# A change to a kernel

A Trainium2 kernel in raw Bass. Each change is traced through the code before it is run; then its result is given, and at the end why.

## The inputs

From the reference program:

~~~python
kernel_name = 'mk_macaron_d1_jaxref_r4_24a286'
~~~

The reference program's inputs, by name, type and shape:

~~~text
L0_attn_x: float32 [2, 2048, 256]
L0_attn_Wq: float32 [256, 256]
L0_attn_bq: float32 [256]
L0_attn_Wk: float32 [256, 256]
L0_attn_bk: float32 [256]
L0_attn_Wv: float32 [256, 256]
L0_attn_bv: float32 [256]
L0_attn_Wo: float32 [256, 256]
L0_attn_bo: float32 [256]
L0_ffn_gate_w: float32 [16, 256]
L0_ffn_Wg: float32 [16, 512, 256]
L0_ffn_Wu: float32 [16, 512, 256]
L0_ffn_Wd: float32 [16, 256, 512]
L0_ffn_Ws_g: float32 [512, 256]
L0_ffn_Ws_u: float32 [512, 256]
L0_ffn_Ws_d: float32 [256, 512]
~~~

## The kernel

This version passes the check below. Parts that the changes do not touch are left out, as marked.

~~~python
from contextlib import ExitStack
import numpy as np
B, S, D = 2, 2048, 256
N = B * S
P = 128
NT = N // P
TPB = S // P
NQ = NT // 4
E, F = 16, 512
CAP = S * 2 // E
H, HD = 16, 16
VW = HD + 1
DC = D // P
FC = F // P
ROW = D + E
WQ = 16
EPS = 1e-5
SAFE_NORMS = 14000.0
XQ_AT = 100 * 1024
EARLY = 2
# ... lines 21 to 27 stand in the diff
NBITS = 30
ROWS_RING = 4
def by_quad_of(a):
    return a.rearrange("(q t p) d -> q p t d", t=4, p=P)
def nc_at(nc):
# ... lines 33 to 35 left out
        self.sem, self.by, self.base, self.total = sem, by, 0, 0
# ... lines 37 to 39 left out
    def done(self, ins):
        self.part(ins, self.by)
# ... lines 42 to 44 left out
    def at(self, n):
        return self.sem, self.base + int(n * self.by)
    def wait(self, eng, n):
        if n > 0:
            eng.wait_ge(*self.at(n))
# ... lines 50 to 52 left out
        self.at = {n: k for k, n in enumerate(names)}
# ... lines 54 to 58 left out
    def wait(self, eng, name, i, d=0):
        v = self.value(name, i, d)
        if isinstance(v, int) and v <= 0:
            return
        eng.wait_ge(self.sem, v)
    def done(self, ins, name):
        assert self.names[self.next] == name, (self.names[self.next], name)
        self.next = (self.next + 1) % self.K
        ins.then_inc(self.sem, 1)
# ... lines 68 to 87 left out
        self.mode, self.S, self.V, self.P, self.free = None, 0, 0, 0, 0
        self.exps, self.scored, self.valued, self.masked = [], [], [], []
        self.ended, self.begin = {}, None
        self.before, self.step = None, None
# ... lines 92 to 96 left out
        o.mode, o.S, o.V, o.P, o.free = self.mode, self.S, self.V, self.P, self.free
        o.exps, o.scored, o.valued, o.masked = list(self.exps), list(self.scored), list(self.valued), list(self.masked)
        o.ended = dict(self.ended)
        o.before, o.step = self, step
# ... lines 101 to 107 left out
        self.ring, self.source, self.share, self.mask_of, self.masks, self.frees = ring, source, share, mask_of, masks, frees
# ... lines 109 to 124 left out
        u, at = o.S, o.pe
# ... lines 126 to 142 left out
        at = max(o.pe, o.exps[self.source[i]] + self.FREED)
# ... lines 144 to 170 left out
        n.pe, n.mode, n.P, n.free = max(o.pe + self.DRAIN, o.bank[j % 2]) + self.PIECE, "P", k + 1, w
# ... lines 172 to 223 left out
class Program:
# ... lines 225 to 235 left out
        self.table = dram("token_table", [N, ROW])
        self.qk = [dram(n, [B * H * 2 * HD, S]) for n in ("q_rows", "k_rows")]
        self.shift = dram("shift", [B * H, 2, S])
    def counter(self, name, by=1):
# ... lines 240 to 243 left out
        at = self.nc.sbuf_base + -self.nc.sbuf_base % 32
# ... lines 245 to 269 left out
    def load_constants(self, st):
        nc, ALU = self.nc, self.ALU
        self.ident = st.sb("ident", [P, P])
# ... lines 273 to 299 left out
        with self.scope() as t, nc.Block() as blk:
            raw, gate = t.sb("raw", [P, 2 * P]), t.sb("gate_raw", [P, DC, E])
            s_in, s_id, s_gate, s_cast = self.own.sem("in"), self.own.sem("ident_in"), self.own.sem("gate_in"), self.own.sem("cast")
            @blk.sync
            def _(sp):
# ... lines 305 to 307 left out
                sp.dma_start(self.ident[:, :], self.ins["c_ident"]).then_inc(s_id, 16)
                sp.dma_start(raw[:, :], self.ins["c_masks"]).then_inc(s_in, 16)
# ... lines 310 to 316 left out
            def _(dve):
# ... lines 318 to 321 left out
                for k, m in enumerate((self.tri, self.ones)):
                    dve.tensor_copy(m[:, :], raw[:, k * P:(k + 1) * P])
# ... lines 324 to 330 left out
                for tt in range(TPB):
                    dve.tensor_scalar(self.token_of[:, tt, :], self.place.to_broadcast([P, E]), float(tt * P), None, ALU.add)
# ... lines 333 to 336 left out
    def ffn(self, x, out, first=0, ready=0, lead=False):
        nc, ALU, ACT, AX, bass = self.nc, self.ALU, self.ACT, self.AX, self.bass
        f32, f32r, bf16 = self.f32, self.f32r, self.bf16
        J, NI, W = NQ, NQ + E, 4 * P
        KN = 6
        with self.scope() as t, nc.Block() as blk:
# ... lines 343 to 347 left out
            raw = [t.sb("raw_g", [P, DC, F]), t.sb("raw_u", [P, DC, F])]
            columns_at = [region(f"columns{h}", 32 * KB) for h in range(2)]
            raw.append(t.sb("raw_d", [P, FC, D]))
# ... lines 351 to 353 left out
            XT = [columns_at[h]("XT", [P, J, DC, W], f32r) for h in range(2)]
            wts = [weights_at[k]("wts", [P, 6, DC * F], f32r) for k in range(2)]
            xn_all = weights_at[0]("xn", [P, KN, 4, D], f32)
            hT = [hidden_at(f"hT{h}", [P, 2, FC, W], f32r, 16 * KB * h) for h in range(2)]
            xq_all = hidden_at("xq", [P, J, 4, D], f32)
            gl, hf = t.sb("gl", [P, 2, W]), t.sb("hf", [P, 2, W])
            eo = t.sb("eo", [P, 2, 4, D])
# ... lines 361 to 366 left out
            std, rstd, shift = (t.sb(n_, [P, 2, 4]) for n_ in ("std", "rstd", "shift"))
# ... lines 368 to 371 left out
            pD = t.ps("pD", [P, 2, 2, D])
# ... lines 373 to 375 left out
                           for k, o in ((0, 0), (0, NT * E), (1, 0)))
            lgT = spare[:, 1, NT * E:NT * E + W]
            pL = lambda b: pD[:, b, :, :].rearrange("p r d -> p (r d)")
            by_tile = lambda b: (pX, pC)[b][:, :].rearrange("p (t h e) -> p t e h", h=2, e=E)
            pT = lambda q, c: pGU[:, 2 * (q % 2) + c, :]
# ... lines 381 to 387 stand in the diff
            def xn(q):
# ... lines 389 to 394 stand in the diff
            column = lambda s: s if s < J else s % 2
            sig = self.counter
            s_x = [sig(f"x{q}", 16) for q in range(J)]
            s_raw = [sig(f"raw{w}", 16) for w in range(3)]
            s_stored = [sig(f"stored{k}", 16) for k in range(KN)]
# ... lines 400 to 404 left out
            s_lg, s_lgT = sig("pe_lg"), sig("act_lgT")
            s_LT, s_L, s_turned, s_T, s_G, s_U, s_D, s_tot, s_rpe = (sig("pe_" + n_) for n_ in
                ("LT", "L", "rows", "T", "G", "U", "D", "tot", "route"))
            s_std, s_xn, s_xh, s_ex, s_gelu, s_hh, s_wh = (sig("act_" + n_) for n_ in
                ("std", "xn", "xh", "ex", "gelu", "hh", "wh"))
# ... lines 410 to 416 stand in the diff
            search = {at: n for n, at in enumerate(hooks[:NBITS])}
            TE = TPB * E
            G = P // WQ
            NG = E // G
            FAR, ROUND = 4096.0, float(3 << 22)
# ... lines 422 to 447 left out
            def grouped(v, mask):
                with nc.allow_low_precision(reason="counts up to four"):
                    link(v, v.tensor_reduce(in_group[:, :, :, :].rearrange("p b g e -> p (b g) e"),
                                            mask[:, :, :, :].rearrange("p b (g r) e -> p (b g) e r", r=TG), AX.X, ALU.add))
            def thresholds(v):
                s_go.done(v.tensor_scalar(diag[:, :], self.pick, best[:, :].bitcast(f32), None, ALU.mult))
# ... lines 454 to 463 left out
            def needed(v):
                v.wait_ge(*s_rpe.at(2))
                s_go.done(v.tensor_scalar(need[:, :, :], by_expert, -1.0, float(CAP), ALU.mult, ALU.add))
            def select(v):
# ... lines 468 to 472 left out
                link(v, v.tensor_tensor(flat(fits), flat(fits), flat(eq), ALU.mult))
                link(v, v.tensor_tensor(flat(sel), flat(fits), flat(gt), ALU.add))
                grouped(v, sel)
                s_go.bump(v)
            def slots(v):
                v.wait_ge(*s_rpe.at(4))
                link(v, v.scalar_tensor_tensor(rank, flat(sel), -FAR, pC[:, :], ALU.mult, ALU.add))
                link(v, v.tensor_scalar(rank, rank, FAR - 1.0, None, ALU.add))
                link(v, v.tensor_scalar(quot, rank, 1.0 / WQ, 0.5 / WQ - 0.5, ALU.mult, ALU.add))
            def digits(v):
                link(v, v.tensor_scalar(quot, quot, ROUND, None, ALU.add))
# ... lines 484 to 501 left out
            def columns_of(v, b):
# ... lines 503 to 505 left out
                cols = own[:, b, :, :, :].rearrange("p n w g -> p (n w) g")
# ... lines 507 to 509 left out
            def rows_of(v):
                v.wait_ge(*s_rpe.at(7))
                link(v, v.tensor_tensor(mine, pC[:, :].rearrange("p (c w g) -> p c w g", w=8, g=G),
                                        self.own_column.unsqueeze(1).unsqueeze(3).to_broadcast([P, B * NG * 2, 8, G]), ALU.mult))
                link(v, v.tensor_reduce(found[:, :, :, :, :].rearrange("p b n h g -> p (b n h) g"),
                                        mine.rearrange("p c w g -> p c g w"), AX.X, ALU.add))
                for b in range(B):
                    m = v.tensor_scalar(idx[:, :, b, :].rearrange("p (n g) h -> p n h g", g=G), found[:, b, :, :, :],
                                        float(b * S), None, ALU.add)
                s_idx.done(m)
# ... lines 520 to 562 left out
            tv, xv, ov = quads(self.table[:, 0:D]), quads(x), quads(out)
            shared_src = [self.ins[n_].rearrange("(c p) f -> p c f", p=P) for n_ in ("WsgT", "WsuT", "WsdT")]
            expert_src = [self.ins[n_].rearrange("e (c p) f -> e p c f", p=P) for n_ in ("WgT", "WuT", "WdT")]
            def split_hi(a, k, w):
                s_wh.done(a.activation(weight(k, w, 0), raw[w][:, :, :], ACT.Copy))
            def split_lo(eng, k, w, by):
                by.done(eng.tensor_tensor(weight(k, w, 1), raw[w][:, :, :], weight(k, w, 0).bitcast(f32), ALU.subtract))
            @blk.sync
            def _(sp):
                def load_x(q):
                    s_x[q].done(sp.dma_start(xq(q), xv[q]))
                def load_weight(e, w):
                    s_wl.wait(sp, 3 * (e - 1) + w + 1)
                    s_raw[w].done(sp.dma_start(raw[w][:, :, :], expert_src[w][e]))
# ... lines 577 to 579 left out
                for q in range(J):
                    if q >= first and not ready:
                        load_x(q)
                for w in range(3):
                    s_raw[w].done(sp.dma_start(raw[w][:, :, :], shared_src[w]))
                if ready:
                    for k in range(4):
                        self.s_out[k].wait(sp, 2)
# ... lines 588 to 590 left out
                for w in range(3):
                    s_wls.wait(sp, w + 1)
                    s_raw[w].done(sp.dma_start(raw[w][:, :, :], expert_src[w][0]))
                with nc.allow_non_contiguous_dma(reason="64-byte rows"):
                    for b in range(B):
                        for j in range(4):
                            s_scores.part(sp.dma_start(self.table[:, D:ROW].rearrange("(b j t p) e -> b j p t e", b=B, t=4, p=P)[b][j],
# ... lines 598 to 618 left out
            def _(t_):
                def turn_x(q):
                    if q >= ready:
                        t_.wait_ge(*s_xn.at(q - ready + 1))
                    elif q < AHEAD:
                        t_.wait_ge(*self.s_ahead.at(q + 1))
                    else:
                        t_.wait_ge(*self.s_norm.at(q + 1))
                    s_xh.wait(t_, 2 * (q - 1))
# ... lines 628 to 634 stand in the diff
                    b, r = q // 4, q % 4
                    for c in range(DC):
                        for h in range(2):
                            m = t_.matmul(pL(b), self.gate[:, c, (3 - r) * 2 * E:(3 - r) * 2 * E + P], XT[h][:, q, c, :],
                                          start=(r, c, h) == (0, 0, 0), stop=(r, c, h) == (3, DC - 1, 1))
                    s_L.done(m)
                def turn_logits(b):
                    t_.wait_ge(*s_lgT.at(b + 1))
                    for j in range(4):
                        m = t_.transpose((pX, pC)[b][:, j * P:(j + 1) * P], lgT[:, j * P:(j + 1) * P], self.ident[:, :])
# ... lines 645 to 653 left out
                def gu(s, f, hook={}):
                    i = s - 1
                    n, k, col = 4 * i + f, slot(i), column(i)
                    if f == 0:
                        s_xl.wait(t_, 2 * max(i + 1, J))
                        if i < J:
                            t_.wait_ge(*s_wls.at(2))
                        else:
                            s_wl.wait(t_, 3 * (i - J) + 2)
                    for w, (ps, user, by) in enumerate(((pG, s_gelu, s_G), (pU, s_mul, s_U))):
                        user.wait(t_, n - 1)
                        for c in range(DC):
                            cols = slice(f * P, (f + 1) * P)
                            m = self.product3(t_, ps(f % 2), weight(k, w, 0)[:, c, cols], weight(k, w, 1)[:, c, cols],
                                              XT[0][:, col, c, :], XT[1][:, col, c, :], c == 0, c == DC - 1)
                            if c == DC - 1:
# ... lines 670 to 672 left out
                def rows_down(d, q, c, to):
                    k = slot(d)
                    rows_ = slice(q * P, (q + 1) * P)
                    return self.product3(t_, to, hT[0][:, d % 2, c, rows_], hT[1][:, d % 2, c, rows_],
                                         weight(k, 2, 0)[:, c, :], weight(k, 2, 1)[:, c, :], c == 0, c == FC - 1)
                def down(s, h, hook={}):
                    d = s - 2
                    if h == 0:
                        t_.wait_ge(*s_hl.at(4 * (d + 1)))
                        if d < J:
                            t_.wait_ge(*s_wls.at(3))
# ... lines 684 to 707 left out
                def turn(item, c):
                    if c == 0:
                        s_rows[item % 2].wait(t_, (item - J) // 2 + 1)
                    if item > J:
                        s_xl.wait(t_, 2 * (item - 1) + c + 1)
# ... lines 713 to 762 left out
            def _(a):
                def deviation(q):
                    n = q - ready
                    a.wait_ge(*s_mv.at(n + 1))
                    s_rstd.wait(a, n - 1)
                    s_std.done(a.activation(std[:, n % 2, :], mv[:, n % 2, :, 1], ACT.Sqrt, bias=self.eps[:, :]))
                def normalize(q):
                    n = q - ready
                    a.wait_ge(*s_shift.at(n + 1))
                    if ready:
                        s_LT.wait(a, ring(q) + 1 if ring(q) < AHEAD else 0)
                    elif q >= KN:
                        s_stored[q % KN].wait(a, 1)
                        s_LT.wait(a, q - KN + 1)
                    for j in range(4):
                        m = a.activation(xn(q)[:, j, :], xq(q)[:, j, :], ACT.Identity, bias=shift[:, n % 2, j:j + 1],
                                         scale=rstd[:, n % 2, j:j + 1])
                    s_xn.done(m)
                def columns(q):
                    a.wait_ge(*s_LT.at(q + 1))
                    for c in range(DC):
                        s_xh.done(a.activation(XT[0][:, q, c, :], pT(q, c), ACT.Copy))
                def gathered(item):
                    s_U.wait(a, 4 * (item - 1))
                    for c in range(DC):
                        s_T.wait(a, 2 * (item - J) + c + 1)
                        s_xh.done(a.activation(XT[0][:, column(item), c, :], turned(c), ACT.Copy))
# ... lines 790 to 793 left out
                def exps(b):
                    a.wait_ge(*s_dif.at(b + 1))
                    tiles = slice(b * TPB, (b + 1) * TPB)
# ... lines 797 to 807 left out
                def split(item, w):
                    s_raw[w].wait(a, item - J + 2)
                    if item == J:
                        a.wait_ge(*s_LT.at(J))
                        for k in range(KN):
                            s_stored[k].wait(a, kept[k])
                    elif w < 2:
                        s_U.wait(a, 4 * (item - 1))
                    else:
# ... lines 817 to 832 stand in the diff
                else:
                    deviation(0)
                    for q in range(J + 1):
                        if q < J:
                            normalize(q)
                        if q + 1 < J:
                            deviation(q + 1)
                        if q >= 1:
                            columns(q - 1)
# ... lines 842 to 849 left out
                a.wait_ge(*s_xn.at(J - ready))
# ... lines 851 to 865 left out
                if lead:
# ... lines 867 to 869 left out
                    s_wh.done(a.activation(self.lead_w[0][:, :, :], self.qkv_raw[:, :, :], ACT.Copy))
# ... lines 871 to 873 left out
            def _(v):
                def statistics(q):
                    n = q - ready
                    if not ready:
                        v.wait_ge(*s_x[q].at(1))
                    s_mv.wait(v, n - 1)
                    for j in range(4):
                        m = v.bn_stats(st6[:, n % 2, j, :], xq(q)[:, j, :])
                    s_st6.done(m)
                    v.wait_ge(*s_st6.at(n + 1))
                    s_std.wait(v, n - 1)
                    s_shift.wait(v, n - 1)
                    self.settle(v)
                    for j in range(4):
                        m = v.bn_aggr(mv[:, n % 2, j, :], st6[:, n % 2, j, :])
                    s_mv.done(m)
                def scale(q):
                    n = q - ready
                    v.wait_ge(*s_std.at(n + 1))
                    s_xn.wait(v, n - 1)
                    s_rstd.done(v.reciprocal(rstd[:, n % 2, :], std[:, n % 2, :]))
                    v.wait_ge(*s_rstd.at(n + 1))
                    s_shift.done(v.scalar_tensor_tensor(shift[:, n % 2, :], mv[:, n % 2, :, 0], -1.0, rstd[:, n % 2, :],
                                                        ALU.mult, ALU.mult))
                def low_columns(q):
                    for c in range(DC):
                        v.wait_ge(*s_xh.at(2 * q + c + 1))
                        s_xl.done(v.tensor_tensor(XT[1][:, q, c, :], pT(q, c), XT[0][:, q, c, :].bitcast(f32), ALU.subtract))
# ... lines 902 to 908 left out
                def softmax_out(b):
# ... lines 910 to 915 left out
                    s_soft.done(v.tensor_tensor(scores[:, :, b, :, :], ex[:, ts, :].rearrange("p (t j) e -> p j t e", j=4), total, ALU.mult))
                def decide(n):
                    v.wait_ge(*s_tot.at(n + 1))
                    link(v, v.scalar_tensor_tensor(drop[:, :], pC[:, 0:1], float(CAP), self.powers[:, n:n + 1], ALU.is_lt, ALU.mult))
# ... lines 920 to 923 left out
                def side(s, h):
                    n = search.get((s, h))
                    if n is not None:
# ... lines 927 to 930 left out
                        with nc.allow_low_precision(reason="counts up to 512"):
                            s_cnt.done(v.tensor_scalar(ge[:, :], rows[:, :, :].rearrange("p j k -> p (j k)"), cand[:, :].bitcast(f32),
                                                       None, ALU.is_ge, ALU.add, accum_out=cnt[:, :]))
# ... lines 934 to 939 left out
                def mul(s, f):
# ... lines 941 to 945 left out
                    s_mul.done(v.tensor_tensor(hf[:, f % 2, :], gl[:, f % 2, :], pU(f % 2), ALU.mult))
# ... lines 947 to 950 left out
                def gathered(item):
                    for c in range(DC):
                        v.wait_ge(*s_xh.at(2 * item + c + 1))
                        s_xl.done(v.tensor_tensor(XT[1][:, column(item), c, :], turned(c),
                                                  XT[0][:, column(item), c, :].bitcast(f32), ALU.subtract))
                def evacuate(s, h):
# ... lines 957 to 966 left out
                    for r in range(2):
                        q = 2 * h + r
                        if d < J:
                            m = v.scalar_tensor_tensor(eo[:, k, q, :], pD[:, h, r, :], 0.5, eo[:, k, q, :], ALU.mult, ALU.add)
                        else:
                            m = v.tensor_scalar(eo[:, k, q, :], pD[:, h, r, :], wt[:, k, q:q + 1], 0.5, ALU.mult, ALU.mult)
                    s_ev.done(m)
                def evacuate_last(d):
# ... lines 975 to 977 left out
                    for q in range(4):
                        v.wait_ge(*s_Dq.at(q + 1))
                        s_evq.done(v.tensor_scalar(eo[:, k, q, :], own_bank(q), wt[:, k, q:q + 1], 0.5,
                                                   ALU.mult, ALU.mult))
                def gate_weights(item):
                    s_ev.wait(v, 2 * (item - 1))
# ... lines 984 to 1006 stand in the diff
                            statistics(q)
                        if q >= 3:
                            low_columns(q - 3)
                        if q < J:
                            scale(q)
# ... lines 1012 to 1080 left out
                if lead:
                    self.counter("proj_w", 16).wait(v, 2)
                    s_wh.wait(v, 3 * (E + 1) + 1)
# ... lines 1084 to 1099 left out
                    s_shift.done(v.scalar_tensor_tensor(self.lead[:, 1, :], mv[:, J % 2, :, 0], -1.0, self.lead[:, 0, :],
                                                        ALU.mult, ALU.mult))
                    s_shift.wait(v, J + 1)
            @blk.gpsimd
            def _(g):
                def gather(item):
                    k, e = item % 2, item - J
# ... lines 1107 to 1111 left out
                    for q in range(4):
                        s_rows[k].part(g.indirect_dma_start(xr[:, k, q, :], None, self.table[:, :],
                                                            bass.IndirectOffsetOnAxis(rows_[:, q:q + 1], 0)), 16)
                def scatter(item):
                    k, e = item % 2, item - J
# ... lines 1117 to 1122 left out
                    for q in range(4):
                        if item == NI - 1:
                            g.wait_ge(*s_evq.at(q + 1))
                            self.settle(g)
                        elif q % 2 == 0:
                            g.wait_ge(*s_ev.at(2 * item + q // 2 + 1))
                            self.settle(g)
                        sent = g.indirect_dma_start(out, bass.IndirectOffsetOnAxis(rows_[:, q:q + 1], 0), eo[:, k, q, :],
                                                    None, compute_op=ALU.add)
                        if item == NI - 1 and q < 2:
                            s_so[q].done(sent)
                        else:
                            s_sc[k].part(sent, 16)
# ... lines 1136 to 1152 stand in the diff
                    s_stored[ring(q)].done(g.dma_start(tv[q], xn(q)))
# ... lines 1154 to 1160 stand in the diff
                    if d == J - 3:
                        g.wait_ge(*s_idx.at(1))
                        g.wait_ge(*s_scores.at(1))
                        for k in range(KN):
                            s_stored[k].wait(g, kept[k])
# ... lines 1166 to 1174 left out
    def projections(self, st, x):
        nc, ALU, ACT, bass, AX = self.nc, self.ALU, self.ACT, self.bass, self.AX
        f32, f32r, bf16, sig = self.f32, self.f32r, self.bf16, self.counter
        J, W, KS = NQ, 4 * P, ROWS_RING
        with self.scope() as t, nc.Block() as blk:
# ... lines 1180 to 1183 left out
            xq_ring = t.sb("xq", [P, 2, 4, D])
            xq = lambda q: xq_ring[:, q % 3 - 1, :, :] if q > 1 and q % 3 else self.lead_x[q % 3][:, :, :]
            xn = t.sb("xn", [P, 2, 4, D])
            st6, mv = t.sb("st6", [P, 2, 4, 6]), t.sb("mv", [P, 2, 4, 2])
            std, rstd, shift = (t.sb(n_, [P, 2, 4]) for n_ in ("std", "rstd", "shift"))
            rstd_of = lambda q: rstd[:, q % 2, :] if q else self.lead[:, 0, :]
            shift_of = lambda q: shift[:, q % 2, :] if q else self.lead[:, 1, :]
            xT = [self.sk_at(f"xT{h}", [P, 2, DC, W], f32r, (16 + 8 * h) * 1024) for h in range(2)]
# ... lines 1192 to 1200 left out
            pX = t.ps("pX", [P, DC, W])
            pQ = t.ps("pQ", [P, 3, W])
            pV = t.ps("pV", [P, 2, 2, D])
# ... lines 1204 to 1210 left out
            s_std, s_xn, s_xh, s_sq, s_hi, s_ve = (sig("proj_act_" + n_) for n_ in ("std", "xn", "xh", "sq", "hi", "v"))
            s_set, s_st6, s_mv, s_rstd, s_shift, s_xl, s_turn, s_norm, s_top, s_flag = (
                sig("proj_dve_" + n_) for n_ in ("set", "stats", "mv", "rstd", "shift", "xl", "turn", "norm", "top", "flag"))
# ... lines 1214 to 1256 left out
            def _(t_):
# ... lines 1258 to 1264 left out
                def rows(n):
# ... lines 1266 to 1268 left out
                    for c in range(DC):
                        cols = slice(k * P, (k + 1) * P)
# ... lines 1271 to 1273 left out
                def first_rows():
                    cols = slice(0, P)
# ... lines 1276 to 1324 left out
            def _(a):
                def deviation(q):
                    a.wait_ge(*s_mv.at(q))
                    s_rstd.wait(a, q - 2)
                    s_std.done(a.activation(std[:, q % 2, :], mv[:, q % 2, :, 1], ACT.Sqrt, bias=self.eps[:, :]))
                def normalize(q):
                    s_shift.wait(a, q)
                    s_T.wait(a, 2 * (q - 1))
                    for j in range(4):
                        m = a.activation(xn[:, q % 2, j, :], xq(q)[:, j, :], ACT.Identity, bias=shift_of(q)[:, j:j + 1],
                                         scale=rstd_of(q)[:, j:j + 1])
                        if q == 0 and j < 3:
                            s_n0.done(m)
                    s_xn.done(m)
                def columns(q):
                    s_V.wait(a, 2 * (q - 1))
                    for c in range(DC):
                        a.wait_ge(*s_T.at(2 * q + c + 1))
                        s_xh.done(a.activation(xT[0][:, q % 2, c, :], pX[:, c, :], ACT.Copy))
# ... lines 1344 to 1382 left out
            def _(v):
                def statistics(q):
                    if q == 1:
                        v.wait_ge(*s_x1.at(0))
                    else:
                        s_x[q % 3].wait(v, q // 3 + (q % 3 == 2))
                    s_mv.wait(v, q - 2)
                    for j in range(4):
                        m = v.bn_stats(st6[:, q % 2, j, :], xq(q)[:, j, :])
                    s_st6.done(m)
                    v.wait_ge(*s_st6.at(q))
                    s_std.wait(v, q - 2)
                    s_shift.wait(v, q - 2)
                    self.settle(v)
                    for j in range(4):
                        m = v.bn_aggr(mv[:, q % 2, j, :], st6[:, q % 2, j, :])
                    s_mv.done(m)
                def scale(q):
                    v.wait_ge(*s_std.at(q))
                    s_xn.wait(v, q - 1)
                    s_rstd.done(v.reciprocal(rstd[:, q % 2, :], std[:, q % 2, :]))
                    v.wait_ge(*s_rstd.at(q))
                    s_shift.done(v.scalar_tensor_tensor(shift[:, q % 2, :], mv[:, q % 2, :, 0], -1.0, rstd[:, q % 2, :],
                                                        ALU.mult, ALU.mult))
                def low_columns(q):
                    for c in range(DC):
                        v.wait_ge(*s_xh.at(2 * q + c + 1))
                        s_xl.done(v.tensor_tensor(xT[1][:, q % 2, c, :], pX[:, c, :], xT[0][:, q % 2, c, :].bitcast(f32), ALU.subtract))
# ... lines 1411 to 1490 left out
    def exact_shift(self):
# ... lines 1492 to 1494 left out
        with self.scope() as t, nc.Block() as blk:
# ... lines 1496 to 1498 left out
            ident = t.sb("ident", [P, P], self.bf16)
# ... lines 1500 to 1508 left out
            s_mask, s_ident, s_again = self.own.sem("mask"), self.own.sem("ident"), self.own.sem("again")
# ... lines 1510 to 1519 left out
            def _(sp):
                def run(sp):
# ... lines 1522 to 1534 left out
                    for h in range(4):
                        sp.dma_start(self.shift_rows(0, h), self.shift[h]).then_inc(s_again, 16)
# ... lines 1537 to 1547 left out
            def _(v):
                def run(v):
                    v.tensor_copy(ident[:, :], self.ident[:, :]).then_inc(s_ident, 1)
                    v.sem_inc(s_go, 1)
                    def head(b, h):
# ... lines 1553 to 1563 left out
                        dve_h.done(v.tensor_scalar(halves[:, 0, :], pM[:, 0:P], -1.0, None, ALU.mult), "hi")
                        dve_h.wait(v, "hi", h)
                        dve_h.done(v.scalar_tensor_tensor(halves[:, 1, :], pM[:, 0:P], -1.0,
                                                          halves[:, 0, :].bitcast(self.f32), ALU.mult, ALU.subtract), "lo")
# ... lines 1568 to 1572 left out
            def _(t_):
                def run(t_):
                    t_.wait_ge(s_mask, 2)
                    t_.wait_ge(s_ident, 1)
                    def head(b, h):
                        with t_.Fori(0, TPB) as q:
                            dve_t.wait(t_, "query", h * TPB + q)
                            for c in range(S // 512):
                                o = pS[:, c * 512:(c + 1) * 512]
                                t_.matmul(o, qc[:, :], ka[:, c * 512:(c + 1) * 512], start=True, stop=False)
                                m = t_.matmul(o, ident[:, :], mask[:, bass.ds(q * -P + (OFF + c * 512), 512)],
# ... lines 1584 to 1586 left out
                        pe_h.done(t_.transpose(pM[:, 0:P], mx[:, :], self.ident[:, :]), "turned")
                    heads(t_, head)
                guarded(t_, run)
    def load_head(self, sp, g, hh, cols, loaded):
# ... lines 1591 to 1595 left out
        for a_, dst in enumerate((self.sq, self.sk)):
            for lo, n in ((0, 2 * HD), (2 * HD, HD)) if a_ == 0 else ((0, HD), (HD, 2 * HD)):
                loaded.part(sp.dma_start(dst[base + lo:base + lo + n, k, pair, cols].bitcast(self.f32),
                                         self.head_rows(a_, head // H)[0:n, head % H, cols]), 16)
# ... lines 1600 to 1602 left out
        at = 64 * (hh % 2) + 3 * HD
        return self.sq[at:at + 2, g % 2, hh // 2, :].bitcast(self.f32)
    def load_shift(self, sp, g, hh):
        self.s_ld[g % 2][hh // 2].part(sp.dma_start(self.shift_rows(g, hh), self.shift[g * 4 + hh]), 16)
    def attention(self, x, out):
        nc, ALU, ACT, bass = self.nc, self.ALU, self.ACT, self.bass
        f32, f32r, sig = self.f32, self.f32r, self.counter
        NG, GH = B * H // 4, 4
        QB = S // 512
# ... lines 1612 to 1614 left out
        RING = 3
        with self.scope() as t, nc.Block() as blk:
            sq, sk, vres = self.sq, self.sk, self.vres
            pr = t.sb("pr", [P, 4 * NR, 512])
            prs = t.sb("prs", [P, 2, 6, 512])
# ... lines 1620 to 1625 stand in the diff
            seed = t.sb("seed", [P, 4], self.i32)
            wo = [t.sb(f"wo{h}", [P, DC, D], f32r) for h in range(2)]
            bias, bias_v = t.sb("bias", [P, D]), t.sb("bias_v", [P, DC])
            turned_at = self.region(t, "turned", 4 * 1024)
            yT = [turned_at(f"yT{h}", [P, 512], f32r, 2048 * h) for h in range(2)]
            raw = turned_at("raw", [P, DC, D], f32)
            pS = t.ps("pS", [P, RING, 2, 512])
            pO = t.ps("pO", [P, 2, 512])
            blocks = [(g, qb) for g in range(NG) for qb in range(QB)]
# ... lines 1635 to 1667 left out
            quads = ([(m, c) for c in range(DC) for m in range(QB)] + [(m, c) for c in range(DC) for m in range(QB, 2 * QB)])
            last_of = lambda m, c: ((m // QB) * GB + 2 * c + 1) * QB + m % QB
# ... lines 1670 to 1687 left out
            def quiet(w, span):
                while taken & set(range(w, w + span)):
                    w += 1
                taken.update(range(w, w + span))
                return w
            taken = {w + d for at in (ends_at, split_at) for w in at for d in range(3)} | set(piece_at)
            heads_at = {over[g - 2] - RING: g for g in range(2, NG)}
            stats_at, root_at, norm_at, store_at, table_at = {}, {}, {}, {}, {}
            for m in range(READY):
# ... lines 1697 to 1702 stand in the diff
            bias_at = {}
            for m in range(2 * QB):
                behind = [w + 2 for w, mc in split_at.items() if mc == (m - 1, 0)]
                bias_at[quiet(max([BIASED, *behind] + ([table_at_of[m - QB] + TURNED] if m >= QB else [])), 2)] = m
            assert all(w < next(s_ for s_, mc in split_at.items() if mc == (m, 0)) for w, m in bias_at.items())
            ahead_at = over[NG - 2] - 1
            assert max(table_at) < NW and len(heads_at) == NG - 2
# ... lines 1710 to 1712 left out
            self.s_out = s_out = [sig(f"attn_out{k}", 16) for k in range(4)]
            self.s_table, self.s_ahead = sig("attn_table", 16), sig("attn_ahead", 16)
            s_ln, self.s_norm = sig("attn_dve_ln"), sig("attn_dve_norm")
            s_ones = sig("attn_dve_ones")
            table = by_quad_of(self.table[:, 0:D])
            s_S, s_O, s_piece = (sig("attn_pe_" + n_) for n_ in ("S", "O", "piece"))
            s_exp = sig("attn_act_exp")
            s_mask = sig("attn_pool_mask")
            s_copy, s_rs, s_y, s_yq, s_free, s_yT, s_wh, s_xb = (sig("attn_dve_" + n_) for n_ in
                ("copy", "rs", "y", "yq", "free", "yT", "w", "xb"))
# ... lines 1723 to 1728 stand in the diff
                    s_xin[m % 4].done(sp.dma_start(mine_of(m), by_quad(x)[m]))
                def store(m):
                    sp.wait_ge(*s_free.at(place[m, 1, 1] + 1))
                    s_out[m % 4].done(sp.dma_start(by_quad(out)[m], mine_of(m)))
                for hh in range(GH):
                    self.load_head(sp, 0, hh, slice(S // 2, S), self.s_rest)
                sp.wait_ge(*s_ones.at(1))
                for hh in range(GH):
                    self.load_head(sp, 1, hh, slice(0, S), self.s_ld[1][hh // 2])
                    self.load_shift(sp, 1, hh)
                s_w.done(sp.dma_start(raw[:, :, :], self.ins["WoT"].rearrange("(c p) f -> p c f", p=P)))
# ... lines 1740 to 1744 left out
                    residual(m)
                def heads(g):
                    sp.wait_ge(*s_S.at(over[g - 2] + 1))
                    for hh in range(GH):
                        self.load_head(sp, g, hh, slice(0, S), self.s_ld[g % 2][hh // 2])
# ... lines 1750 to 1756 stand in the diff
                for w in range(NW):
                    if w in heads_at:
                        heads(heads_at[w])
                    if w in store_at:
                        store(store_at[w])
                    if w in table_at:
                        normalized(table_at[w])
                    if w == ahead_at:
                        sp.wait_ge(*s_S.at(over[NG - 2] + 1))
                        for q in range(AHEAD):
                            self.s_ahead.done(sp.dma_start(self.xn_ahead[:, q, :, :], table[q]))
                for m in range(READY, 8):
                    store(m)
            @blk.tensor
            def _(t_):
                def operands(j, kt, h, e, lo):
                    g, qb = blocks[j]
                    rows = slice(64 * e, 64 * e + KR)
                    return sk[rows, g % 2, h, kt * P:(kt + 1) * P], sq[rows, g % 2, h, lo:(qb + 1) * 512]
                arrived = set()
                def here(j, h):
                    g = blocks[j][0]
                    if (g, h) not in arrived:
                        arrived.add((g, h))
                        self.s_ld[g % 2][h].wait(t_, g // 2 + 1)
                    if (g, blocks[j][1]) == (0, QB // 2) and "rest" not in arrived:
                        arrived.add("rest")
                        t_.wait_ge(*self.s_rest.at(1))
                def scores(u):
# ... lines 1786 to 1794 left out
                    else:
                        j, kt = a_, 4 * blocks[a_][1]
                        parts = [(b_, 1, slice(0, 384)), (b_, 3, slice(384, 512))] if b_ < 2 else [(h, 2, slice(256 * h, 256 * h + 256)) for h in range(2)]
                        for h, c, cols in parts:
                            here(j, h)
                            for e in range(2):
                                key, query = operands(j, kt + c, h, e, blocks[j][1] * 512 + c * P)
                                m = t_.matmul(to[:, e, cols], key, query, start=True, stop=True)
# ... lines 1803 to 1826 left out
                def project(m_, c, r):
                    t_.wait_ge(*s_wh.at(2))
# ... lines 1829 to 1885 left out
            def _(v):
                blocks_of = lambda a_: a_.rearrange("p (k d) -> p k d", d=2 * HD)
                flat = lambda a_: a_.rearrange("p k d -> p (k d)")
                def turn(j, part=slice(0, 512)):
# ... lines 1890 to 1892 left out
                def heads_of(j, part=slice(0, 16), again=0):
# ... lines 1894 to 1904 left out
                    s_y.done(v.tensor_tensor(yb[:, c, qb, part, of:of + HD], blocks_of(tO[:, :])[:, part, 0:HD],
                                             rs[:, j % 2, part].unsqueeze(2).to_broadcast([P, part.stop - part.start, HD]), ALU.mult))
                def split(m, c, part=slice(0, 512), again=0):
# ... lines 1908 to 1913 left out
                    s_yq.done(v.transpose(yq[:, part], flat(yb[:, c, m % QB, :, :])[:, part]))
                    v.wait_ge(*s_yq.at(k + 1 + again))
                    s_yT.done(v.tensor_scalar(yT[0][:, part], yq[:, part], bias_v[:, c:c + 1], None, ALU.add))
                    v.wait_ge(*s_yT.at(2 * k + 1 + 2 * again))
                    s_yT.done(v.scalar_tensor_tensor(yT[1][:, part], yq[:, part], bias_v[:, c:c + 1], yT[0][:, part].bitcast(f32),
                                                     ALU.add, ALU.subtract))
                def with_bias(m):
                    s_xin[m % 4].wait(v, m // 4 + 1)
                    v.wait_ge(*s_b.at(2))
                    s_xb.done(v.tensor_tensor(mine_of(m), mine_of(m), bias[:, :].unsqueeze(1).to_broadcast([P, 4, D]), ALU.add))
                def add(m, c, r):
# ... lines 1925 to 1928 left out
                    two = acc[:, 4 * (m % QB) + 2 * r:4 * (m % QB) + 2 * r + 2, :]
                    from_ = at_end(m, c, r) if (m, c, r) in late else pO[:, piece_behind[m, c, r] % 2, :]
                    s_free.done(v.tensor_tensor(two, from_.rearrange("p (t d) -> p t d", d=D), two, ALU.add))
# ... lines 1932 to 1936 left out
                def statistics(m):
                    v.wait_ge(*s_free.at(place[m, 1, 1] + 1))
                    for j in range(4):
                        i = v.bn_stats(st6[:, j, :], mine_of(m)[:, j, :])
                    link(i)
                    self.settle(v)
                    for j in range(4):
                        i = v.bn_aggr(mv[:, j, :], st6[:, j, :])
                    link(i)
                def inverse_root():
                    link(v.tensor_scalar(var[:, :], mv[:, :, 1], EPS, None, ALU.add))
                    link(v.tensor_scalar(half_var[:, :], var[:, :], -0.5, None, ALU.mult))
                    link(v.tensor_scalar(seed[:, :], var[:, :].bitcast(self.i32), 1, None, ALU.logical_shift_right))
                    link(v.tensor_scalar(root[:, :].bitcast(self.i32), seed[:, :], -1.0, float(0x5f3759df), ALU.mult, ALU.add))
                    for _ in range(4):
                        link(v.tensor_tensor(square[:, :], root[:, :], root[:, :], ALU.mult))
                        link(v.tensor_tensor(square[:, :], square[:, :], half_var[:, :], ALU.mult))
# ... lines 1954 to 1962 stand in the diff
                    if n in stats_at:
                        statistics(stats_at[n])
                    if n in root_at:
                        inverse_root()
                    if n in norm_at:
                        normalize(norm_at[n])
                    if n == 60:
                        v.wait_ge(*s_w.at(1))
                        s_wh.done(v.tensor_copy(wo[0][:, :, :], raw[:, :, :]))
                        v.wait_ge(*s_wh.at(1))
                        s_wh.done(v.tensor_tensor(wo[1][:, :, :], raw[:, :, :], wo[0][:, :, :].bitcast(f32), ALU.subtract))
# ... lines 1974 to 1976 left out
                    if n in piece_at:
                        add(*piece_at[n])
# ... lines 1979 to 1986 left out
                for again in range(2):
                    turn(j, slice(256 * again, 256 * again + 256))
                for again in range(2):
                    heads_of(j, slice(8 * again, 8 * again + 8), again)
                    split(*quads[-1], slice(256 * again, 256 * again + 256), again)
                for piece in late:
                    add(*piece)
    def attn(self, x, out):
        sig = self.counter
# ... lines 1996 to 2011 left out
def build(nc, ins, out):
    prog = Program(nc, ins, out)
    with prog.scope() as st:
# ... lines 2015 to 2018 left out
        prog.ffn(prog.x2, out, ready=READY)
# ... lines 2020 to 2024 left out
    be = np.arange(B * E)
# ... lines 2026 to 2063 left out
~~~

## The check

Each version is built for the chip and then run in the instruction-level simulator with its race detector on. The run must end, and the outputs must be finite and agree with the reference within bounds. A version can fail by a data race, a semaphore race, a deadlock, NaN or inf, wrong values, a read of memory that it has not written, or a refusal by the build. The simulator fills memory that was never written with NaN and refuses most reads of bytes that still belong to an earlier tile. The race detector takes semaphore waits and drains, with what follows from them, as order. Queue order serves between TensorE's matmuls and transposes, except in the row-tile case below; on another engine it does not order a compute instruction's write after an earlier compute instruction's read, whatever the distance. It also counts as data races, when nothing orders them, two engines on one PSUM bank and 32-partition quadrant, reads included; two matmuls from different row tiles of one tiling mode into one bank and quadrant; and two Pool instructions in which different Q7 cores both read or both write the same 16 partitions, the cores being counted from each operand's start partition. A wait on an engine's compute instruction covers its earlier compute instructions. Most reads of SBUF or PSUM bytes last written under another tensor's name are refused, padding included.

## Change 1, to the kernel above

~~~diff
--- before.py
+++ after.py
@@ -21,7 +21,7 @@
 WARM = 128
 LEAD_AT = 16 * 1024
 QKV_AT = 216 * 1024
-AHEAD, READY = 4, 5
+AHEAD, READY, APART = 4, 7, 6
 LOADS = 30
 BIASED = 62
 TURNED = 16
@@ -381,7 +381,7 @@
             pG, pU = (lambda b: pGU[:, b, :]), (lambda b: pGU[:, 2 + b, :])
             turned = lambda c: (pX, pC)[c][:, :]
             held = lambda q: self.acc[:, 4 * (q % 4):4 * (q % 4) + 4, :]
-            ring = lambda q: (q - (ready > 0)) % KN
+            ring = lambda q: (q - ready + AHEAD if ready else q) % KN
             kept = [sum(ring(q) == k for q in range(ready, J)) for k in range(KN)]
             def xq(q):
                 return held(q) if ready else (self.first_x if q < first else xq_all)[:, q, :, :]
@@ -389,6 +389,10 @@
                 if q < ready:
                     return self.xn_ahead[:, q, :, :] if q < AHEAD else held(q)
                 return xn_all[:, ring(q), :, :]
+            def row(q, j, cols):
+                if q == APART and q < ready:
+                    return self.apart[:, j // 2, :].rearrange("p (t d) -> p t d", d=D)[:, j % 2, cols]
+                return xn(q)[:, j, cols]
             def weight(k, w, h):
                 return wts[k][:, 2 * w + h, :].rearrange("p (c f) -> p c f", c=FC if w == 2 else DC)
             slot = lambda s: 1 if s < J else s % 2
@@ -410,7 +414,7 @@
             s_st6, s_mv, s_rstd, s_shift, s_xl, s_soft, s_rowed, s_mul, s_hl, s_ev, s_wl, s_wt, s_dif, s_cnt, s_v, s_go, s_hot, s_idx = (
                 sig("dve_" + n_) for n_ in ("stats", "mv", "rstd", "shift", "xl", "soft", "rows", "mul", "hl", "ev", "wl", "wt",
                                             "dif", "cnt", "route", "go", "hot", "idx"))
-            s_wls = sig("pool_wl")
+            s_wls, s_whs = sig("pool_wl"), sig("pool_wh")
             s_Dq, s_evq = sig("pe_last_D"), sig("dve_last_ev")
             own_bank = lambda q: (pD[:, 0, 0, :], pX[:, 0:D], pD[:, 1, 0, :], pC[:, 0:D])[q]
             hooks = [(1, h) for h in "cfg"] + [(s, h) for s in range(2, J + 1) for h in "abcdefg"]
@@ -628,7 +632,7 @@
                     s_xl.wait(t_, 2 * (q - 1))
                     for j in range(4):
                         for c in range(DC):
-                            m = t_.transpose(pT(q, c)[:, j * P:(j + 1) * P], xn(q)[:, j, c * P:(c + 1) * P], self.ident[:, :])
+                            m = t_.transpose(pT(q, c)[:, j * P:(j + 1) * P], row(q, j, slice(c * P, (c + 1) * P)), self.ident[:, :])
                     s_LT.done(m)
                 def logits(q):
                     t_.wait_ge(*s_xl.at(2 * (q + 1)))
@@ -817,16 +821,13 @@
                         s_D.wait(a, 2 * (item - 1))
                     split_hi(a, slot(item), w)
                 if ready:
-                    deviation(ready)
-                    columns(0)
-                    deviation(ready + 1)
-                    normalize(ready)
-                    columns(1)
-                    normalize(ready + 1)
-                    deviation(ready + 2)
-                    columns(2)
-                    normalize(ready + 2)
-                    for q in range(3, J):
+                    for q in range(ready, J):
+                        deviation(q)
+                        if q > ready:
+                            normalize(q - 1)
+                        columns(q - ready)
+                    normalize(J - 1)
+                    for q in range(J - ready, J):
                         columns(q)
                         if q == J - 2:
                             logits_out(0)
@@ -984,23 +985,19 @@
                     col = xr[:, item % 2, :, :].rearrange("p q w -> p w q")[:, D + item - J:D + item - J + 1, :]
                     s_wt.done(v.tensor_copy(wt[:, item % 2, :].unsqueeze(1), col))
                 def split(item, w):
-                    s_wh.wait(v, 3 * (item - J + 1) + w + 1)
+                    s_wh.wait(v, 3 * (item - J + (0 if ready else 1)) + w + 1)
                     split_lo(v, slot(item), w, s_wl)
                 if ready:
-                    statistics(ready)
-                    statistics(ready + 1)
-                    scale(ready)
-                    low_columns(0)
-                    scale(ready + 1)
-                    statistics(ready + 2)
-                    low_columns(1)
-                    scale(ready + 2)
-                    for q in range(2, J):
+                    for q in range(ready, J):
+                        statistics(q)
+                        scale(q)
+                        low_columns(q - ready)
+                    for q in range(J - ready, J):
                         low_columns(q)
                     softmax_in(0)
                     for k in range(4):
                         self.s_out[k].wait(v, 2)
-                    v.wait_ge(*self.s_table.at(READY))
+                    v.wait_ge(*self.s_table.at(READY + 1))
                 else:
                     for q in range(J + 3):
                         if q < J:
@@ -1136,17 +1133,19 @@
                 def split_shared(w):
                     if ready:
                         s_raw[w].wait(g, 1)
-                        s_wh.done(g.tensor_copy(weight(1, w, 0), raw[w][:, :, :]))
-                    s_wh.wait(g, w + 1)
+                        s_whs.done(g.tensor_copy(weight(1, w, 0), raw[w][:, :, :]))
+                        s_whs.wait(g, w + 1)
+                    else:
+                        s_wh.wait(g, w + 1)
                     n = weight(1, w, 0).shape[1] // 2
                     for half in range(2):
                         part = slice(half * n, (half + 1) * n)
                         m = g.tensor_tensor(weight(1, w, 1)[:, part, :], raw[w][:, part, :], weight(1, w, 0)[:, part, :].bitcast(f32),
                                             ALU.subtract)
                     s_wls.done(m)
+                if ready:
+                    split_shared(0)
                 for q in range(ready, J):
-                    if ready:
-                        split_shared(q - ready)
                     g.wait_ge(*s_xn.at(q - ready + 1))
                     if not ready and q >= KN:
                         s_stored[q % KN].wait(g, 1)
@@ -1154,7 +1153,9 @@
                     if not ready and 5 <= q <= 7:
                         split_shared(q - 5)
                 if ready:
-                    g.wait_ge(*self.s_table.at(READY))
+                    split_shared(1)
+                    split_shared(2)
+                    g.wait_ge(*self.s_table.at(READY + 1))
                 for d in range(J):
                     g.wait_ge(*s_ev.at(2 * (d + 1)))
                     s_so[d % 2].done(g.dma_start(ov[d], eo[:, d % 2, :, :]))
@@ -1620,6 +1621,7 @@
             tO, yq = t.sb("tO", [P, 512]), t.sb("yq", [P, 512])
             rs = t.sb("rs", [P, 2, 16])
             yb = self.rows_at("yb", [P, DC, QB, 16, 2 * HD], f32)
+            self.apart = yb[:, :, APART % QB, :, :].rearrange("p c k d -> p c (k d)")
             self.acc = acc = self.rows_at("acc", [P, TPB, D], f32, 16 * 1024)
             st6, mv = t.sb("st6", [P, 4, 6]), t.sb("mv", [P, 4, 2])
             var, half_var, root, square, shift = (t.sb(n_, [P, 4]) for n_ in ("var", "half_var", "root", "square", "shift"))
@@ -1697,6 +1699,10 @@
                 store_at[done_at[m] + 1] = m
                 stats_at[quiet(max([done_at[m] + 1, *(w + 4 for w in root_at)]), 2)] = m
                 root_at[quiet(max([w + 2 for w in (*stats_at, *norm_at)]), 4)] = m
+                if m == APART:
+                    norm_at[quiet(max(root_at) + 4, 1)] = m
+                    table_at[max(norm_at) + 1] = m
+                    continue
                 norm_at[quiet(max(max(root_at) + 5, done_at[m] + 14, *(w + LOADS for w in heads_at if w <= done_at[m] < w + LOADS)), 2)] = m
                 table_at[max(norm_at) + 3] = m
             table_at_of = {m: w for w, m in table_at.items()}
@@ -1723,6 +1729,7 @@
             split_no = {mc: k for k, mc in enumerate(quads)}
             by_quad = by_quad_of
             mine_of = lambda m: acc[:, 4 * (m % QB):4 * (m % QB) + 4, :]
+            rows_of = lambda m, j: self.apart[:, j // 2, (j % 2) * D:(j % 2) * D + D] if m == APART else mine_of(m)[:, j, :]
             @blk.sync
             def _(sp):
                 def residual(m):
@@ -1750,7 +1757,11 @@
                         self.load_shift(sp, g, hh)
                 def normalized(m):
                     sp.wait_ge(*self.s_norm.at(m + 1))
-                    self.s_table.done(sp.dma_start(table[m], mine_of(m)))
+                    if m == APART:
+                        for c in range(DC):
+                            self.s_table.done(sp.dma_start(table[m][:, 2 * c:2 * c + 2, :], self.apart[:, c, :].rearrange("p (t d) -> p t d", d=D)))
+                    else:
+                        self.s_table.done(sp.dma_start(table[m], mine_of(m)))
                     if m < 4:
                         sp.wait_ge(*self.s_table.at(m + 1))
                         residual(4 + m)
@@ -1954,9 +1965,10 @@
                         link(v.scalar_tensor_tensor(root[:, :], square[:, :], 1.5, root[:, :], ALU.add, ALU.mult))
                     link(v.scalar_tensor_tensor(shift[:, :], mv[:, :, 0], -1.0, root[:, :], ALU.mult, ALU.mult))
                 def normalize(m):
-                    s_out[m % 4].wait(v, m // 4 + 1)
+                    if m != APART:
+                        s_out[m % 4].wait(v, m // 4 + 1)
                     for j in range(4):
-                        i = v.tensor_scalar(mine_of(m)[:, j, :], mine_of(m)[:, j, :], root[:, j:j + 1], shift[:, j:j + 1], ALU.mult, ALU.add)
+                        i = v.tensor_scalar(rows_of(m, j), mine_of(m)[:, j, :], root[:, j:j + 1], shift[:, j:j + 1], ALU.mult, ALU.add)
                     self.s_norm.done(i)
                 s_ones.done(v.memset(sk[:, 1, :, :].bitcast(f32), 1.0))
                 for n in range(NW):
~~~

### Trace

1. The diff, in order.
- Constants: READY 5 to 7, new APART = 6.
- `ring`: another slot formula for `xn_all`, so also for `s_stored` and `kept`.
- `row`: PE source for quad 6 becomes `self.apart`.
- New semaphore `s_whs`.
- PE `turn_x` reads `row`.
- ACT and DVE openings of the second `ffn` become loops over range(ready, J).
- DVE `split` threshold drops by 3 when ready.
- DVE and Pool wait on `s_table.at(READY + 1)`.
- Pool `split_shared` counts on `s_whs`; w = 1, 2 move behind the x store.
- Attention: `apart` is a view of `yb`; `norm_at` and `table_at` get a special case for m = 6; `rows_of`; two table DMAs for m = 6; no `s_out` wait in `normalize(6)`.

2. Shapes. N = 4096, NT = 32, J = NQ = 8, TPB = 16, QB = 4, DC = 2. `yb` is [128, 2, 4, 16, 32] fp32, 16 KiB per partition, bytes 0 to 16 KiB of `rows_at`; `acc` starts at 16 KiB. `apart` = `yb[:, :, 2]`, [128, 2, 512], and its (k d) merge is contiguous. `rows_of(6, j)` is `apart[:, j // 2, (j % 2) * 256 : +256]`: j = 0 gives c 0, 0:256; j = 3 gives c 1, 256:512. `row(6, j, cols)` views the same half. The table DMA sends `apart[:, c, :]` as two 256-wide rows to t = 2c, 2c+1. All three mappings agree. In the first `ffn`, `q < ready` is false, so `self.apart` is never touched.

3. Does `normalize(6)` overwrite `yb` bytes still needed? Index 2 of the `QB` axis is used by `heads_of` and `split` for qb = 2. Quad 6 is final only after (6, 0) and (6, 1) were transposed from `yb`, and `statistics(6)` waits `s_free.at(place[6, 1, 1] + 1)`. After each `v.transpose` DVE runs `v.wait_ge(*s_yq.at(k + 1 + again))`, so the write after read is ordered even without trusting DVE queue order. The remaining block has qb = 3 and writes another index. Closed.

4. Does the missing `s_out` wait matter for m = 6? The other quads are normalised in place over `mine_of(m)` while `store(m)` may read it. For m = 6 the output is `apart`, and `mine_of(6)` is only read by both. Quads 4 and 5 keep `s_out[0]` and `s_out[1]` at 2. `root` and `shift` reused from m = 5 to 6: the linked waits inside `statistics` and at the start of `inverse_root` lie after `normalize(5)` and before `root` is rewritten. Closed.

5. `s_table` arithmetic. m = 0..5 give six increments and m = 6 gives two: eight, which is READY + 1. Waits at m + 1 occur only for m < 4, each directly after its own DMA, so no later DMA is in flight to fill the count. The final waits take the full total of 8, which only all DMAs together can reach. No semaphore race there.

6. Schedule. Does the m = 6 work fit before NW? By the printed score parts a block has 8·qb full units plus 5 diagonal ones, so the last block (qb = 3) has 29 windows. Quad 6 finishes some windows into that span; then stats (+1, span 2), root (+2, span 4), norm (+4) and table (+1) take about 8 windows plus slips from `quiet`. The tighter m = 6 case fits that budget. For m = 5, block qb = 2 adds 21 windows, so done + 14 + 3 is well inside. `done_at`, `piece_at` and `late` stand in left-out lines; `assert max(table_at) < NW` would refuse an overflow. Nothing printed shows one. `table_at_of[m - QB]` needs only m = 0..3.

7. Sync queue order. For m = 5 the store is at done + 1 and its table copy follows the norm at done + 14 or later; `normalize(5)` needs the store, which is already issued. For m = 6 the table copy waits `s_norm` = 7, which DVE reaches without help from anything behind it in the sync queue. `range(READY, 8)` stores m = 7 at the end. Every quad is stored once; no cycle.

8. Second `ffn`, `ring`. Only q = 7: (7 − 7 + 4) % 6 = 4, so slot 4 is written, `kept` = [0,0,0,0,1,0] and `s_stored[4]` gets 1. `normalize(7)` has ring 4 ≥ AHEAD and waits for no transpose; slots 0 to 3 are those guarded against the four ahead quads. Slot 4 lies at 16 KiB, past four 4 KiB quads. With ready = 0, q % 6 is the old value. ACT `split(J, w)` waits `s_LT` = 8 and `s_stored[4]` = 1 before overwriting the region. Closed.

9. Second `ffn`, engine openings. DVE: statistics(7), scale(7), low_columns(0), then 1..7. ACT: deviation(7), columns(0), normalize(7), columns(1..7). Deviation needs mv 1; scale needs std 1, already produced; columns(0) needs LT 1 from `s_ahead`; low_columns(0) needs xh 1; normalize needs shift 1, produced before DVE waits on xh. PE turn_x(4), (5), (6) wait `s_norm` 5, 6, 7 and turn_x(7) waits `s_xn` 1. PE turn_x(2) waits xl 2, after columns(0). Middle trip q = 4: LT 5, xh 9 and 10, xl 9 and 10. Last trip q = 7: LT 8, xh 16, xl 16. No wait circle; indices n stay 0.

10. Are `apart` bytes still intact when PE and the table DMA read them? The danger is an `ffn` tensor over the first half of the rows region; that placement is in left-out lines. The evident candidate is `hT0`. Any H write for item 0 follows `gu`, which needs `s_xl` = 16 and hence every transpose; it also follows DVE `mul`, behind `v.wait_ge(*self.s_table.at(READY + 1))` and the `s_out` waits. Both readers are covered for that tensor, and the name read is still `yb`.

11. `s_wh` and `s_whs`. With ready, Pool gives `s_whs` 1, 2, 3 and waits each before the low half. ACT alone gives `s_wh`: item 8, w = 0 makes 1, and DVE waits 3·0 + 0 + 1 = 1; item 9, w = 2 makes 6, and DVE waits 6; item 23, w = 2 makes 48 against 48. In the first `ffn` ACT does the shared ones too, so the + 1 stays. The old `s_wh` waits in the printed lead block belong to the lead call, and the second call has no `lead`.

12. Moving shared splits 1 and 2 on Pool: PE waits `s_wls` 2 for G/U and 3 for D; sync waits `s_wls` w + 1 before reloading `raw[w]`. Pool waits only `s_xn` 1 and `s_raw` there, neither dependent on `s_wls`. Copy and subtraction start on the same partitions, so each Q7 core keeps its own 16, and the self-wait gives the order that the Trainium skill's GPSIMD page demands for a Pool result.

13. Weighing. No printed line yields a fault. The riskiest new access is the PE and DMA read of `apart` in `yb` after attention ends; the `s_xl` = 16 chain and the `s_table` = 8 wait close it against the hidden buffers. Leftover risk lies in the unseen placement and in the schedule asserts. The forecast is a pass.

Verdict before the run: it passes the check (chance of passing: 80 in 100).

### Result

The version passed the check. It also gave the right result on a Trainium2 chip.

## Why change 1 passed

A near version failed with a semaphore race:

~~~text
SemaphoreRace: Activation (I-18965) increments semaphore 148:49_act_wh from 55 to 56 and is not ordered after Pool (I-21206)'s wait for it >= 55, which can be met by Pool (I-21204) (incremented it to 55) and also by this update: on hardware the wait may pass after either.
~~~

From that version to this one:

~~~diff
--- before.py
+++ after.py
@@ -415,5 +415,5 @@
                 sig("dve_" + n_) for n_ in ("stats", "mv", "rstd", "shift", "xl", "soft", "rows", "mul", "hl", "ev", "wl", "wt",
                                             "dif", "cnt", "route", "go", "hot", "idx"))
-            s_wls = sig("pool_wl")
+            s_wls, s_whs = sig("pool_wl"), sig("pool_wh")
             s_Dq, s_evq = sig("pe_last_D"), sig("dve_last_ev")
             own_bank = lambda q: (pD[:, 0, 0, :], pX[:, 0:D], pD[:, 1, 0, :], pC[:, 0:D])[q]
@@ -986,5 +986,5 @@
                     s_wt.done(v.tensor_copy(wt[:, item % 2, :].unsqueeze(1), col))
                 def split(item, w):
-                    s_wh.wait(v, 3 * (item - J + 1) + w + 1)
+                    s_wh.wait(v, 3 * (item - J + (0 if ready else 1)) + w + 1)
                     split_lo(v, slot(item), w, s_wl)
                 if ready:
@@ -1134,6 +1134,8 @@
                     if ready:
                         s_raw[w].wait(g, 1)
-                        s_wh.done(g.tensor_copy(weight(1, w, 0), raw[w][:, :, :]))
-                    s_wh.wait(g, w + 1)
+                        s_whs.done(g.tensor_copy(weight(1, w, 0), raw[w][:, :, :]))
+                        s_whs.wait(g, w + 1)
+                    else:
+                        s_wh.wait(g, w + 1)
                     n = weight(1, w, 0).shape[1] // 2
                     for half in range(2):
~~~

The place most likely to break is the count of the shared weight copies, because the change moves `split_shared(1)` and `split_shared(2)` behind the Pool store of quad 7.

In the near version Pool and Activation both incremented `s_wh`. The first `ffn` and its lead copy leave it at 3·17 + 1 = 52, so Pool's third shared copy makes 55 and the first expert `split_hi` makes 56. These are the message's numbers. Activation's `split(J, 0)` waits for the second `raw[0]` load (behind `s_wls` 1), `s_LT` and `s_stored`. None of these needs the third copy, so either increment could meet Pool's wait for 55.

The kernel before the change also shared `s_wh`. There the last `split_shared(q - ready)` stood ahead of the last store on Pool, and Activation's `s_stored` waits ordered it behind the copies.

Now `s_whs.done(...)` and `s_whs.wait(g, w + 1)` keep Pool's count to itself, and `(0 if ready else 1)` drops three from DVE's threshold. The code gives the counts; the message names the fault: a wait can be met by an increment from elsewhere that is ordered neither after the wait nor after the increments it counts. The near version's effect on a chip is not run; its message says the wait may pass early there.

The trace in hindsight. Step 11 decided it: Pool alone feeds `s_whs`, and in the second call ACT alone feeds `s_wh`. It recounts correctly, up to 48 against 48. It did not say that the moved splits lose the order that `s_stored` gave.

Step 12 is false in "Pool waits only `s_xn` 1 and `s_raw` there": Pool also waits `s_whs` 1, 2 and 3, the self-wait that the same step names later. The GPSIMD page demands a wait where a different core wrote the partitions that are read; a copy and subtraction that keep each core on its own 16 are not that case.

Steps 6 and 10 rested on left-out lines: the window counts and `done_at`, and `hT0` as "the evident candidate" over the `apart` bytes. The pass settles that the build's asserts hold and that no race or foreign-name read was reported in the simulator; the chip run gave the right result.

To carry over. When a change moves one engine's increments of a semaphore shared with another engine, check which wait ordered the two before and whether the move removed it; matching totals are not enough.
